# A change to a kernel

A Trainium2 kernel in Tile. Each change is traced through the code before it is run; then its result is given, and at the end why.

## The reference

~~~python
import numpy as np
import jax
import jax.numpy as jnp
def _softmax(x, axis=-1):
    return jax.nn.softmax(x, axis=axis)
def _gelu(x):
    return jax.nn.gelu(x, approximate=True)
def _silu(x):
    return jax.nn.silu(x)
def _sigmoid(x):
    return jax.nn.sigmoid(x)
def _layernorm(x, axis=-1, eps=1e-05):
    m = jnp.mean(x, axis=axis, keepdims=True)
    v = jnp.var(x, axis=axis, keepdims=True)
    return (x - m) / jnp.sqrt(v + eps)
def _scatter_add(tgt, idx, src, axis=0):
    return tgt.at[idx].add(src)
def _segment_sum(src, seg, n):
    return jax.ops.segment_sum(src, seg, n)
kernel_name = 'mk_gnn_resnorm_d1_gnn_r8_98109c'
def setup_inputs(seed: int=0):
    np.random.seed(seed)
    _w = jnp.asarray
    def _rec_inputs():
        import jax
        import jax.numpy as jnp
        _gk = jax.random.key(seed)
        x = -8.776e-05 + 1 * jax.random.normal(jax.random.fold_in(_gk, 1), (12500, 128), jnp.float32)
        src = jax.random.randint(jax.random.fold_in(_gk, 2), (400000,), 0, 12500, jnp.int32)
        dst = jnp.minimum((12500 * jax.random.uniform(jax.random.fold_in(_gk, 3), (400000,)) ** 2.0).astype(jnp.int32), 99999)
        _o = jnp.argsort(dst, stable=True)
        src = src[_o]
        dst = dst[_o]
        edge_weight = jax.random.uniform(jax.random.fold_in(_gk, 12), (400000,), jnp.float32, 0.0, 12)
        return (x, src, dst, edge_weight)
    x, src, dst, edge_weight = _rec_inputs()
    def _L0_gnn_setup():
        import jax, jax.numpy as jnp
        import numpy as np
        import math
        N_ATOMS = 5000
        HIDDEN = 128
        NUM_RBF = 50
        CUTOFF = 10.0
        N_EDGES = 80000
        key = jax.random.key(seed)
        ks = jax.random.split(key, 12)
        s = lambda fan_in: 1.0 / np.sqrt(fan_in)
        inp = {'h': jax.random.normal(ks[0], (N_ATOMS, HIDDEN), dtype=jnp.float32), 'edge_index': jax.random.randint(ks[1], (2, N_EDGES), 0, N_ATOMS, dtype=jnp.int64), 'distances': jax.random.uniform(ks[2], (N_EDGES,), dtype=jnp.float32) * 12.0, 'fw1': jax.random.uniform(ks[3], (NUM_RBF, HIDDEN), jnp.float32, -s(NUM_RBF), s(NUM_RBF)), 'fb1': jnp.zeros((HIDDEN,), jnp.float32), 'fw2': jax.random.uniform(ks[4], (HIDDEN, HIDDEN), jnp.float32, -s(HIDDEN), s(HIDDEN)), 'fb2': jnp.zeros((HIDDEN,), jnp.float32), 'pw': jax.random.uniform(ks[5], (HIDDEN, HIDDEN), jnp.float32, -s(HIDDEN), s(HIDDEN)), 'pb': jnp.zeros((HIDDEN,), jnp.float32), 'mw1': jax.random.uniform(ks[6], (HIDDEN, HIDDEN), jnp.float32, -s(HIDDEN), s(HIDDEN)), 'mb1': jnp.zeros((HIDDEN,), jnp.float32), 'mw2': jax.random.uniform(ks[7], (HIDDEN, HIDDEN), jnp.float32, -s(HIDDEN), s(HIDDEN)), 'mb2': jnp.zeros((HIDDEN,), jnp.float32)}
        return inp
    _L0_gnn_all = _L0_gnn_setup()
    _L0_gnn_in = {k: v for k, v in _L0_gnn_all.items() if k in ('fw1', 'fb1', 'fw2', 'fb2', 'pw', 'pb', 'mw1', 'mb1', 'mw2', 'mb2')}
    del _L0_gnn_all
    return {'x': x, 'src': src, 'dst': dst, 'edge_weight': edge_weight, 'L0_gnn_fw1': _L0_gnn_in['fw1'], 'L0_gnn_fb1': _L0_gnn_in['fb1'], 'L0_gnn_fw2': _L0_gnn_in['fw2'], 'L0_gnn_fb2': _L0_gnn_in['fb2'], 'L0_gnn_pw': _L0_gnn_in['pw'], 'L0_gnn_pb': _L0_gnn_in['pb'], 'L0_gnn_mw1': _L0_gnn_in['mw1'], 'L0_gnn_mb1': _L0_gnn_in['mb1'], 'L0_gnn_mw2': _L0_gnn_in['mw2'], 'L0_gnn_mb2': _L0_gnn_in['mb2']}
def reference(x, src, dst, edge_weight, L0_gnn_fw1, L0_gnn_fb1, L0_gnn_fw2, L0_gnn_fb2, L0_gnn_pw, L0_gnn_pb, L0_gnn_mw1, L0_gnn_mb1, L0_gnn_mw2, L0_gnn_mb2):
    import jax
    import jax.numpy as jnp
    def _L0_gnn_ref(h, edge_index, distances, fw1, fb1, fw2, fb2, pw, pb, mw1, mb1, mw2, mb2):
        import jax, jax.numpy as jnp
        import numpy as np
        import math
        N_ATOMS = 5000
        HIDDEN = 128
        NUM_RBF = 50
        CUTOFF = 10.0
        N_EDGES = 80000
        src, dst = (edge_index[0], edge_index[1])
        num_atoms = h.shape[0]
        width = CUTOFF / NUM_RBF * 0.5
        centers = jnp.linspace(0.0, CUTOFF, NUM_RBF)
        rbf = jnp.exp(-(distances[:, None] - centers) ** 2 / (2.0 * width * width))
        cut = 0.5 * (jnp.cos(jnp.pi * distances / CUTOFF) + 1.0) * (distances <= CUTOFF).astype(h.dtype)
        W = (jax.nn.silu(rbf @ fw1 + fb1) @ fw2 + fb2) * cut[:, None]
        messages = (h[src] @ pw + pb) * W
        agg = jax.ops.segment_sum(messages, dst, num_segments=num_atoms)
        return h + (jax.nn.silu(agg @ mw1 + mb1) @ mw2 + mb2)
    edge_index = jnp.stack([src, dst])
    x = _layernorm(x + _L0_gnn_ref(x, edge_index, edge_weight, L0_gnn_fw1, L0_gnn_fb1, L0_gnn_fw2, L0_gnn_fb2, L0_gnn_pw, L0_gnn_pb, L0_gnn_mw1, L0_gnn_mb1, L0_gnn_mw2, L0_gnn_mb2), axis=-1)
    return x
_drawn_inputs = setup_inputs
def setup_inputs(seed=0):
    import zlib
    import numpy as np
    out = dict(_drawn_inputs(seed))
    spreads = {'L0_gnn_fb1': (0.0, 0.8),
     'L0_gnn_fb2': (0.0, 0.346),
     'L0_gnn_pb': (0.0, 0.432),
     'L0_gnn_mb1': (0.0, 0.512),
     'L0_gnn_mb2': (0.0, 0.1)}
    factors = {'edge_weight': 4.688, 'L0_gnn_fw1': 8.0, 'L0_gnn_fw2': 7.36, 'L0_gnn_pw': 3.245}
    for name, (base, spread) in spreads.items():
        noise = np.random.default_rng([zlib.crc32(name.encode()), seed]).standard_normal(out[name].shape)
        drawn = base * np.exp(spread * noise) if base else spread * noise
        out[name] = jnp.asarray(drawn.astype(out[name].dtype))
    for name, factor in factors.items():
        out[name] = (out[name] * factor).astype(out[name].dtype)
    return out
~~~

## The kernel

This version passes the check below. Parts that the changes do not touch are left out, as marked.

~~~python
import math
from contextlib import ExitStack
import concourse.bass as bass
import concourse.tile as tile
from concourse import mybir
from concourse.bass import ds
from concourse.masks import make_identity
from concourse._compat import with_exitstack
F32 = mybir.dt.float32
BF16 = mybir.dt.bfloat16
I32 = mybir.dt.int32
AF = mybir.ActivationFunctionType
OP = mybir.AluOpType
AX = mybir.AxisListType
PSUM = bass.MemoryType.PSUM
DRAM = bass.MemoryType.DRAM
P = 128
CUTOFF = 10.0
NUM_RBF = 50
KR = NUM_RBF + 1
LN_EPS = 1e-5
W = 128
QT = 4
QE = QT * P
WS = 500
SB = 14
RB = 8
CAP = 160
QB = (0, 26, 54, 81, 109, 141)
NC_ = len(QB) - 1
NQ = QB[-1]
AHEAD = 3
GOT = 8
DONE = (0.162, 5)
NODES = 70
# ... lines 36 to 54 left out
):
    nc = tc.nc
    N, H = x.shape
    E = src.shape[0]
    R = E // (NC_ * P)
    NT = -(-N // P)
    NP = 2 * NQ
    MW = 2 * (NQ * QE + QE)
    assert H == P and E == NC_ * P * R and E % P == 0 and W <= N <= 1 << SB
    assert CAP <= R < 1 << (32 - RB - SB) and 2 * MW % P == 0
    width = CUTOFF / NUM_RBF * 0.5
    keep = ctx.enter_context(tc.tile_pool(name="keep", bufs=1))
    dram = ctx.enter_context(tc.tile_pool(name="dram", bufs=1, space=DRAM))
    work = ctx.enter_context(tc.tile_pool(name="work", bufs=2))
    ps = ctx.enter_context(tc.tile_pool(name="ps", bufs=2, space=PSUM))
    x_sb = {}
    def load_x(t0, name="x4", bufs=8):
        t = work.tile([P, 4, H], F32, name=name, bufs=bufs)
        node_dma(t0, t, x, False)
        x_sb[t0] = t
    def rows(t0, n=4):
        return [min(P, N - t * P) for t in range(t0, min(t0 + n, NT))]
    def alike(r):
        full = sum(1 for m in r if m == P)
        return [v for v in ((0, full, P), (full, len(r) - full, r[-1])) if v[1]]
    def node_dma(t0, sb, dr, store):
        for a, m, k in alike(rows(t0)):
            d = dr[(t0 + a) * P:(t0 + a) * P + m * k].rearrange("(t p) f -> p t f", p=k)
            s = sb[:k, a:a + m]
            nc.sync.dma_start(d, s) if store else nc.sync.dma_start(s, d)
    raw = {}
    def load_rows(c):
        raw[c] = []
        for name, ap, dt in (("r_d", edge_weight, I32), ("r_dst", dst, I32), ("r_src", src, I32)):
            t = work.tile([P, R], dt, name=name, bufs=2)
            v = ap[c * P * R:(c + 1) * P * R].rearrange("(r l) -> r l", r=P)
            nc.sync.dma_start(t, v if ap is not edge_weight else v.bitcast(I32))
            raw[c].append(t)
    order = ctx.enter_context(tc.manual_schedule())
    ident = keep.tile([P, P], F32, name="ident")
    make_identity(nc, ident)
    iota_i = keep.tile([P, WS], I32, name="iota_i")
    nc.gpsimd.iota(iota_i, pattern=[[1, WS]], base=0, channel_multiplier=0)
    part_i = keep.tile([P, 1], I32, name="part_i")
    nc.gpsimd.iota(part_i, pattern=[[0, 1]], base=0, channel_multiplier=1)
    zero_i = keep.tile([P, 2 * MW // (4 * P)], I32, name="zero_i")
    nc.gpsimd.memset(zero_i, 0)
    packed = dram.tile([2, MW], I32, name="packed")
    for k in range(4):
        nc.gpsimd.dma_start(packed.rearrange("s (k w) -> (s k) w", k=P // 2)
                            .rearrange("p (q w) -> p q w", q=4)[:, k], zero_i)
    aggT = keep.tile([P, N], F32, name="aggT")
    def clear(a, b):
        for n0 in range(a, b, 500):
            nc.gpsimd.memset(aggT[:, n0:min(n0 + 500, b)], 0.0)
    clear(0, 3500)
    def row(ap):
        return ap.rearrange("(o f) -> o f", o=1)
    def load(name, shape, ap, eng=nc.sync):
        t = keep.tile(shape, F32, name=name)
        eng.dma_start(t, ap)
        return t
    def load_bias(name, ap, eng=nc.sync):
        return load(name + "_f", [96, H], row(ap).to_broadcast([96, H]), eng)
    load_rows(0)
    pb_f = load_bias("pb", pb, nc.scalar)
    pw_sb = load("pw_sb", [H, H], pw, nc.scalar)
    for t0 in range(0, 24, 4):
        load_x(t0)
    w1_sb = keep.tile([P, H], F32, name="w1_sb")
    def load_weights():
        for p0 in (0, 64):
            nc.sync.dma_start(w1_sb[p0:p0 + NUM_RBF], fw1)
            nc.sync.dma_start(w1_sb[p0 + NUM_RBF:p0 + KR], row(fb1))
        return (load_bias("fb2", fb2), load_bias("mb1", mb1), load_bias("mb2", mb2),
                load("fw2_sb", [H, H], fw2), load("mw1_sb", [H, H], mw1),
                load("mw2_sb", [H, H], mw2))
    half_pi = keep.tile([P, 1], F32, name="half_pi")
    nc.vector.memset(half_pi, math.pi / 2)
    warm = keep.tile([P, 1], F32, name="warm")
    nc.scalar.copy(warm, half_pi)
    ones = keep.tile([P, P], F32, name="ones")
    nc.vector.memset(ones, 1.0)
    ones_b = keep.tile([96, QE], BF16, name="ones_b")
    nc.vector.memset(ones_b, 1.0)
    bias_b = {}
    for name in ("pb", "fb2", "mb1", "mb2"):
        bias_b[name] = keep.tile([96, 4, H], BF16, name=name + "_b")
        nc.vector.memset(bias_b[name], 0.0)
    took = keep.tile([P, NC_], F32, name="took")
    nc.vector.memset(took, 0.0)
    iota_n = keep.tile([P, WS], F32, name="iota_n")
    nc.vector.tensor_copy(iota_n, iota_i)
    part_f = keep.tile([P, 1], F32, name="part_f")
    nc.vector.tensor_copy(part_f, part_i)
    before = keep.tile([P, P], F32, name="before")
    nc.vector.tensor_scalar(before, iota_n[:, :P], part_f, None, op0=OP.is_gt)
    side_i = keep.tile([P, 1], I32, name="side_i")
    nc.vector.tensor_scalar(side_i, part_i, 1, None, op0=OP.bitwise_and)
    side = keep.tile([P, 1], F32, name="side")
    nc.vector.tensor_scalar(side, side_i, float(MW), None, op0=OP.mult)
    end = keep.tile([P, 1], F32, name="end")
    nc.vector.tensor_scalar(end, part_f, 2.0, float(2 * NQ * QE), op0=OP.mult, op1=OP.add)
    k_f = keep.tile([P, 1], F32, name="k_f")
    nc.vector.tensor_scalar(k_f, part_f, 64.0, -64.0, op0=OP.is_ge, op1=OP.mult)
    nc.vector.tensor_add(k_f, k_f, part_f)
    rbf_scale = keep.tile([P, 1], F32, name="rbf_scale")
    nc.vector.tensor_scalar(rbf_scale, k_f, float(NUM_RBF), None, op0=OP.is_lt)
    rbf_bias = keep.tile([P, 1], F32, name="rbf_bias")
    nc.vector.tensor_scalar(rbf_bias, k_f, -CUTOFF / (NUM_RBF - 1), rbf_scale,
                            op0=OP.mult, op1=OP.mult)
    def in_parts(name, t):
        b = bias_b[name]
        p = keep.tile([96, H], BF16, name=name + "_p")
        for k in range(3):
            nc.vector.tensor_copy(p, t)
            nc.vector.tensor_copy(b[32 * k:32 * k + 1],
                                  p[32 * k:32 * k + 1, None, :].to_broadcast([1, 4, H]))
            if k < 2:
                nc.vector.tensor_sub(t, t, p)
        return b
    def rows_times(to, lT, w, bias_b, r):
        for a, c, m in alike(r):
            nc.tensor.matmul(to[:m, a:a + c, :], ones_b[:, :m], bias_b[:, :c, :], start=True,
                             stop=False)
            for k in range(a, a + c):
                nc.tensor.matmul(to[:m, k, :], lT[:, k * P:k * P + m], w, start=False,
                                 stop=(k == a + c - 1))
    srci = keep.tile([P, NP, 2], I32, name="srci")
    cut = keep.tile([P, NP, 2], F32, name="cut")
    dl = keep.tile([P, NP, 2], F32, name="dl")
    base_i = keep.tile([1, NP], I32, name="base_i")
    cnt = keep.tile([P, NC_], F32, name="cnt")
    span = keep.tile([P, NC_], F32, name="span")
    run = keep.tile([P, 1], F32, name="run")
    bad_i = keep.tile([1, 1], I32, name="bad_i")
    late_f = keep.tile([P, NC_], F32, name="late_f")
    nc.vector.memset(late_f, 0.0)
    lim = keep.tile([64, NC_], F32, name="lim")
# ... lines 194 to 197 left out
    def done_to(p):
        return int(DONE[0] * max(p - DONE[1], 0) ** 2) - 1
    proj = dram.tile([N, H], F32, name="proj")
    near_d = dram.tile([NP, 2 * P], F32, name="near_d")
    def bank(tag, bufs=2):
        return ps.tile([P, 512], F32, name=tag, tag=tag, bufs=bufs)
    def twice_silu(ph, s, t):
        nc.scalar.activation(t, ph, AF.Tanh, scale=0.5)
        nc.vector.scalar_tensor_tensor(s, t, 1.0, ph, op0=OP.add, op1=OP.mult)
    def fold(to, d, tmp, tmp_i):
        nc.vector.tensor_scalar(tmp_i, d, 1.0 / (2 * CUTOFF), None, op0=OP.mult)
        nc.vector.scalar_tensor_tensor(to, tmp_i, -2 * CUTOFF, d, op0=OP.mult, op1=OP.add)
        nc.vector.scalar_tensor_tensor(to, to, -1.0, to, op0=OP.mult, op1=OP.max)
        nc.vector.tensor_scalar(tmp, to, -1.0, 2 * CUTOFF, op0=OP.mult, op1=OP.add)
        nc.vector.tensor_tensor(to, to, tmp, OP.min)
    def cosine(to):
        nc.scalar.activation(to, to, AF.Sin, bias=half_pi[:to.shape[0]], scale=-math.pi / CUTOFF)
    bits = (R - 1).bit_length()
    LB = RB + SB
    def rowed(dt, name, n=R, bufs=1):
        return work.tile([P, n], dt, name=name, bufs=bufs)
    def pack(c):
        if c + 1 < NC_:
            load_rows(c + 1)
        r_d, r_dst, r_src = raw[c]
        dma = nc.gpsimd if c == 0 else nc.sync
        first = work.tile([P, 1], F32, name="first")
        nc.vector.tensor_copy(first, r_dst[:, 0:1])
        drop = rowed(F32, "drop")
        nc.vector.tensor_scalar(drop, r_d.bitcast(F32), CUTOFF, None, op0=OP.is_gt)
        yield 0.6
        gone = rowed(F32, "gone")
        nc.vector.tensor_tensor_scan(gone, drop, drop, 0.0, op0=OP.add, op1=OP.max)
        yield 1.4
        nc.vector.tensor_scalar(cnt[:, c:c + 1], gone[:, R - 1:R], -1.0, float(R),
                                op0=OP.mult, op1=OP.add)
        step = rowed(I32, "step")
        nc.vector.scalar_tensor_tensor(step, drop, 0.0, gone, op0=OP.is_equal, op1=OP.mult)
        yield 0.9
        at = bank("ms")
        nc.tensor.matmul(at[:, 0:1], before, cnt[:, c:c + 1], start=True, stop=(c == 0))
        if c:
            nc.tensor.matmul(at[:, 0:1], ones, run, start=False, stop=True)
            nc.vector.tensor_add(run, run, cnt[:, c:c + 1])
        else:
            nc.vector.tensor_copy(run, cnt[:, 0:1])
        rel = rowed(I32, "rel")
        nc.vector.tensor_scalar(rel, r_dst, first, None, op0=OP.subtract)
        yield 0.6
        relc = rowed(F32, "drop")
        nc.vector.tensor_scalar(relc, rel, -127.5, None, op0=OP.add)
        yield 0.4
        nc.vector.tensor_reduce(span[:, c:c + 1], relc, AX.X, OP.max, apply_absolute_value=True)
        yield 0.7
        at_f = work.tile([P, 1], F32, name="at_f")
        nc.vector.tensor_scalar(at_f, at[:, 0:1], 2.0, end, op0=OP.mult, op1=OP.min)
        at_i = work.tile([P, 1], I32, name="at_i")
        nc.vector.tensor_add(at_i, at_f, side)
        yield 0.3
        nodes = rowed(I32, "nodes", bufs=2)
        nc.vector.scalar_tensor_tensor(nodes, rel, SB, r_src, op0=OP.logical_shift_left,
                                       op1=OP.bitwise_or)
        yield 0.7
        nc.vector.scalar_tensor_tensor(nodes, step, LB, nodes, op0=OP.logical_shift_left,
                                       op1=OP.bitwise_or)
        yield 0.7
        for b in range(bits):
# ... lines 265 to 269 left out
            yield 0.4
            m = go[:, k:n + k]
            if b < bits - 1:
                after = rowed(I32, "nodes", bufs=2)
                nc.vector.scalar_tensor_tensor(after[:, :n + k], go[:, :n + k], -1,
                                               nodes[:, :n + k], op0=OP.bitwise_xor,
                                               op1=OP.bitwise_and)
                yield 0.7
                nc.vector.copy_predicated(after[:, :n], m, nodes[:, k:n + k])
                nodes = after
            else:
                nc.vector.copy_predicated(nodes[:, :n], m, nodes[:, k:n + k])
            yield 0.7
            nc.vector.copy_predicated(r_d[:, :n], m, r_d[:, k:n + k])
            yield 0.7
        front = nodes[:, :CAP]
        to = rowed(I32, "to", CAP)
        nc.vector.tensor_scalar(to, front, SB, (1 << RB) - 1, op0=OP.logical_shift_right,
                                op1=OP.bitwise_and)
        nc.vector.tensor_scalar(to, to, first, None, op0=OP.add)
# ... lines 290 to 295 left out
        there = rowed(I32, "there", CAP)
        nc.vector.tensor_scalar(there, iota_n[:, :CAP], cnt[:, c:c + 1], -1.0,
                                op0=OP.is_lt, op1=OP.mult)
        line = work.tile([P, CAP, 2], I32, name="line", bufs=2)
        nc.vector.scalar_tensor_tensor(line[:, :, 0], both, 1 << 2 * SB, there,
                                       op0=OP.bitwise_or, op1=OP.bitwise_and)
        nc.vector.tensor_tensor(line[:, :, 1], r_d[:, :CAP], there, OP.bitwise_and)
        yield 0.6
        nc.gpsimd.indirect_dma_start(
            out=packed.rearrange("s (w o) -> (s w) o", o=1),
            out_offset=bass.IndirectOffsetOnAxis(ap=at_i[:, 0:1], axis=0),
            in_=line.rearrange("p e w -> p (e w)"), in_offset=None)
        if c == 0:
            clear(3500, N)
        yield -3
        p0, np_ = 2 * QB[c], 2 * (QB[c + 1] - QB[c])
        pair = work.tile([64, 2, 512], I32, name="pair", bufs=1)
        dma.dma_start(pair[:np_], packed[:, p0 * 512:(p0 + np_) * 512]
                          .rearrange("s (p w) -> p s w", w=512))
        yield -1
        def paired(dt, name):
            return work.tile([64, 256], dt, name=name, bufs=1)[:np_]
        length = paired(I32, "length")
        nc.vector.tensor_tensor(length, pair[:np_, 0, 1::2], pair[:np_, 1, 1::2], OP.bitwise_or)
        dma.dma_start(near_d[p0:p0 + np_], length.bitcast(F32))
        stored.add(c)
        two = paired(I32, "two")
        nc.vector.tensor_tensor(two, pair[:np_, 0, ::2], pair[:np_, 1, ::2], OP.bitwise_or)
        yield 0.7
        part = paired(I32, "part")
        nc.vector.tensor_scalar(part, two, SB, (1 << SB) - 1, op0=OP.logical_shift_right,
# ... lines 327 to 337 left out
        tp = bank("ms").rearrange("p (f j e) -> p f j e", f=4, j=2)
        def to_places(k, f, to):
            for j in range(2):
                nc.tensor.transpose(tp[:, k, j, :np_], f[:, j * P:(j + 1) * P], ident[:np_, :np_])
            nc.vector.tensor_copy(to[:, p0:p0 + np_, :].rearrange("p r j -> p j r"),
                                  tp[:, k, :, :np_])
        to_places(0, f_src, srci)
        part = paired(I32, "part")
        nc.vector.tensor_scalar(part, two, (1 << SB) - 1, None, op0=OP.bitwise_and)
        base = work.tile([64, 1], F32, name="base")[:np_]
        nc.vector.tensor_scalar(base, part[:, 0:1], float(N - W), None, op0=OP.min)
# ... lines 349 to 366 left out
        nc.vector.scalar_tensor_tensor(inside, f_dl, float(W), inside, op0=OP.is_lt, op1=OP.mult)
# ... lines 368 to 372 left out
        yield 0.5
    xT_of = {}
    def turn(t0):
        r = rows(t0)
        n = sum(r)
        xp = bank("pu")
        x4 = x_sb.pop(t0)
        for k, m in enumerate(r):
            nc.tensor.transpose(xp[:, k * P:k * P + m], x4[:m, k, :], ident[:m, :m])
        xT = work.tile([P, 4 * P], F32, name="xT", bufs=3)
        nc.scalar.copy(xT[:, :n], xp[:, :n])
        xT_of[t0] = xT
    def project(t0):
        r = rows(t0)
        h = bank("pa").rearrange("p (k f) -> p k f", k=4)
        rows_times(h, xT_of.pop(t0), pw_sb, bias_b["pb"], r)
        hp = work.tile([P, 4, H], F32, name="hp", bufs=3)
        for a, c, m in alike(r):
            nc.scalar.copy(hp[:m, a:a + c], h[:m, a:a + c])
        node_dma(t0, hp, proj, True)
    d_of, rbf_of, ph_of, t_of, s_of, pu_of, got_of, pa_of, hot_of = ({} for _ in range(9))
    def fetch(q, idx=None):
        got = work.tile([P, QT, H], F32, name="got", bufs=GOT)
        for j in range(QT):
            i = srci[:, 2 * q + j // 2, j % 2:j % 2 + 1] if idx is None else idx[:, j:j + 1]
            nc.gpsimd.indirect_dma_start(
                out=got[:, j, :], out_offset=None, in_=proj,
                in_offset=bass.IndirectOffsetOnAxis(ap=i, axis=0))
        got_of[q] = got
    def quads(o):
        return [q for q in (2 * o, 2 * o + 1) if q < NQ]
    def radial(o, lengths, eng=None):
        d = work.tile([P, QE], F32, name="d", bufs=3)
        for h, ap in enumerate(lengths):
            (eng or nc.sync).dma_start(d[h * 64:h * 64 + 64], ap.to_broadcast([64, QE]))
        d_of[o] = d, len(lengths)
    def radial_of(o, eng=None):
        if 2 * o < NQ:
            assert all(chunk_of(q) in stored for q in quads(o))
            radial(o, [near_d[2 * q:2 * q + 2].rearrange("(o p) e -> o (p e)", o=1)
                       for q in quads(o)], eng)
    def chunk_of(q):
        return max(c for c in range(NC_) if QB[c] <= q)
    def basis(o):
        d, n = d_of.pop(o)
        u = n * 64
        rbf = work.tile([P, QE], F32, name="rbf")
        nc.scalar.activation(rbf[:u], d[:u], AF.Square, bias=rbf_bias[:u], scale=rbf_scale[:u])
        nc.scalar.activation(rbf[:u], rbf[:u], AF.Exp, scale=-1.0 / (2.0 * width * width))
        rbf_of[o] = rbf, n
    def first(o):
        rbf, n = rbf_of.pop(o)
        ph = ps.tile([P, 2, QE], F32, name="ph", bufs=1)
        for h in range(n):
            p0 = h * 64
            nc.tensor.matmul(ph[:, h, :], w1_sb[p0:p0 + KR], rbf[p0:p0 + KR], start=True, stop=True)
        ph_of[o] = ph, n
    def tanh(o):
        ph, n = ph_of[o]
        t = work.tile([P, 2, QE], F32, name="t", bufs=1)
        nc.scalar.activation(t[:, :n], ph[:, :n], AF.Tanh, scale=0.5)
        t_of[o] = t
    def silu(o):
        ph, n = ph_of.pop(o)
        s = work.tile([P, 2, QE], F32, name="s")
        nc.vector.scalar_tensor_tensor(s[:, :n], t_of.pop(o)[:, :n], 1.0, ph[:, :n],
                                       op0=OP.add, op1=OP.mult)
        for h in range(n):
            s_of[2 * o + h] = s[:, h]
    def second(q):
        s = s_of.pop(q)
        pu = bank("pu")
        nc.tensor.matmul(pu, ones_b[:, :P], bias_b["fb2"].rearrange("k j f -> k (j f)"), start=True,
                         stop=False)
        for j in range(QT):
            nc.tensor.matmul(pu[:, j * H:(j + 1) * H], s[:, j * P:(j + 1) * P], fw2_h,
                             start=False, stop=(j == QT - 1))
        pu_of[q] = pu
    def message(q):
        msg = work.tile([P, QT, H], F32, name="msg")
        nc.vector.tensor_mul(msg, pu_of.pop(q).rearrange("p (j f) -> p j f", j=QT), got_of.pop(q))
        return msg
    def place(q):
        hot = work.tile([P, QT, W], F32, name="hot")
        for j in range(QT):
            at = 2 * q + j // 2, slice(j % 2, j % 2 + 1)
            nc.vector.tensor_scalar(hot[:, j, :], iota_n[:, :W], dl[:, at[0], at[1]],
                                    cut[:, at[0], at[1]], op0=OP.is_equal, op1=OP.mult)
        hot_of[q] = hot
    def sum_up(q, msg):
        hot = hot_of.pop(q)
        pa = bank("pa")
        for j in range(QT):
            k = j // 2
            nc.tensor.matmul(pa[:, k * W:(k + 1) * W], msg[:, j, :], hot[:, j, :],
                             start=(j % 2 == 0), stop=(j % 2 == 1))
        pa_of[q] = pa
    bases = {}
    def base_of(q, ks=(0, 1)):
        for k in ks:
            _, v = nc.values_load_multi_w_load_instructions(
                base_i[0:1, 2 * q + k:2 * q + k + 1], engines=[mybir.EngineType.DVE],
                min_val=0, max_val=N - W,
                skip_runtime_bounds_check_because="bases are destinations, and at most N - W")
            bases[q, k] = v[0]
    def add(q):
        pa = pa_of.pop(q)
        for k in range(2):
            to = aggT[:, ds(bases.pop((q, k)), W)]
            nc.vector.tensor_add(to, to, pa[:, k * W:(k + 1) * W])
    late = {}
    z_of, zs_of, st_of = {}, {}, {}
    def node_first(t0):
        n = sum(rows(t0))
        pz = bank("ms")
        nc.tensor.matmul(pz[:, :n], bias_b["mb1"][:, 0, :], ones_b[:, :n], start=True, stop=False)
        nc.tensor.matmul(pz[:, :n], mw1_sb, aggT[:, t0 * P:t0 * P + n], start=False, stop=True)
        t = work.tile([P, QE], F32, name="zt", tag="xT", bufs=3)
        nc.scalar.activation(t[:, :n], pz[:, :n], AF.Tanh, scale=0.5)
        z_of[t0] = pz, t
    def node_silu(t0):
        n = sum(rows(t0))
        pz, t = z_of.pop(t0)
        s = work.tile([P, QE], F32, name="zs", tag="hp", bufs=3)
        nc.vector.scalar_tensor_tensor(s[:, :n], t[:, :n], 1.0, pz[:, :n], op0=OP.add, op1=OP.mult)
        zs_of[t0] = s
    def node_second(t0, st, tag="pu"):
        r = rows(t0)
        y = x_sb[t0]
        py = bank(tag).rearrange("p (k f) -> p k f", k=4)
        rows_times(py, zs_of.pop(t0), late["mw2"], bias_b["mb2"], r)
        for a, c, m in alike(r):
            nc.vector.scalar_tensor_tensor(y[:m, a:a + c], y[:m, a:a + c], 2.0, py[:m, a:a + c],
                                           op0=OP.mult, op1=OP.add)
        for k, m in enumerate(r):
            nc.vector.bn_stats(st[:m, k, :], y[:m, k, :])
    def scales(st, n):
        def tmp(name, dt=F32):
            return work.tile([P, 16], dt, name=name, bufs=1)[:, :n]
        def sts(o, a, v, b, op0, op1):
            nc.vector.scalar_tensor_tensor(o, a, v, b, op0=op0, op1=op1)
# ... lines 514 to 521 left out
        nc.vector.tensor_scalar(g_i, v.bitcast(I32), 1, None, op0=OP.logical_shift_right)
        nc.vector.tensor_scalar(g_i, g_i, -1.0, float(0x5f3759df), op0=OP.mult, op1=OP.add)
        r, by = (work.tile([P, 16], F32, name=k, bufs=2)[:, :n] for k in ("rs", "by"))
# ... lines 525 to 532 left out
    def normalize(t0, rs, by, both=False):
        y = x_sb.pop(t0)
        for k, m in enumerate(rows(t0)):
            if both and k:
                nc.vector.tensor_scalar(y[:m, k, :], y[:m, k, :], rs[:m, k:k + 1], by[:m, k:k + 1],
                                        op0=OP.mult, op1=OP.add)
            else:
                nc.scalar.activation(y[:m, k, :], y[:m, k, :], AF.Identity, bias=by[:m, k:k + 1],
                                     scale=rs[:m, k:k + 1])
        node_dma(t0, y, out, True)
    ready = []
    def scaled(group, st):
        rs, by = scales(st, sum(len(rows(t)) for t in group))
        ready.extend((t, rs[:, t - group[0]:], by[:, t - group[0]:]) for t in group)
    def statistics():
        st = work.tile([P, 16, 6], F32, name="st")
        nc.vector.memset(st, 0.0)
        return st
    def finish(these, st=None, have=()):
        for t0 in these[:4]:
# ... lines 553 to 559 left out
        for k, t0 in enumerate(every):
# ... lines 561 to 578 left out
    for t0 in range(0, NT, 4):
# ... lines 580 to 587 left out
    def nodes(q):
        if ready:
            normalize(*ready.pop(0))
        for k, t0 in enumerate(early + last):
            if begin[t0] - 8 == q:
                load_x(t0)
            if begin[t0] == q:
                node_first(t0)
            if begin[t0] + 1 == q:
                node_silu(t0)
            if begin[t0] + 2 == q:
                if k % 4 == 0 or t0 in last:
                    st_of[0] = statistics()
                node_second(t0, st_of[0][:, k % 4 * 4 if t0 in early else 0:], "ms")
                if t0 in early and (k % 4 == 3 or k + 1 == len(early)):
                    scaled(early[k // 4 * 4:k + 1], st_of[0])
        if q == NQ - 4:
            for t0 in range(0, NT, 4):
                if t0 not in begin:
                    load_x(t0)
    st_of = {}
    def count():
        miss = keep.tile([P, 4], F32, name="miss")
# ... lines 611 to 622 left out
    stored = set()
    chunks = [pack(c) for c in range(NC_)]
    rest = [0] * NC_
    todo = list(range(NC_))
    def advance(c, us):
        while us > 0:
            v = next(chunks[c], None)
            if v is None:
                todo.remove(c)
                break
            if v < 0:
                rest[c] = -v
                break
            us -= v
        return us
    in_parts("pb", pb_f)
    tiles = list(range(0, NT, 4))
    turn(tiles[0])
    turn(tiles[1])
    at_t = 0.0
    weights = None
    for k, t0 in enumerate(tiles):
        if k + 6 < len(tiles):
            load_x(tiles[k + 6])
        if k == 4:
            weights = load_weights()
        project(t0)
        if k + 2 < len(tiles):
            turn(tiles[k + 2])
        t = 1.9 * (k + 1)
        while at_t < t:
            c = 0 if not rest[0] else 1
            v = next(chunks[c])
            if v < 0:
                rest[c] = -v
            else:
                at_t += 1.15 * v
    fb2_f, mb1_f, mb2_f, fw2_sb, mw1_sb, mw2_sb = weights
    rest[0] = 0
    assert not rest[1]
    advance(0, 0.1)
    fw2_h = keep.tile([H, H], F32, name="fw2_h")
    nc.vector.tensor_scalar(fw2_h, fw2_sb, 0.5, None, op0=OP.mult)
    advance(0, 1.15)
    for o in range(2):
        radial_of(o, nc.gpsimd)
    for q in range(AHEAD):
        fetch(q)
    for o in range(2, 4):
        radial_of(o)
    while 0 in todo:
        advance(0, 1.0)
    basis(0)
    first(0)
    in_parts("fb2", fb2_f)
# ... lines 678 to 685 left out
    for q in range(NQ):
        nodes(q)
        if q + AHEAD < NQ:
            assert min(todo, default=NC_) > chunk_of(q + AHEAD)
            fetch(q + AHEAD)
        if q % 2 == 0:
            radial_of(q // 2 + 4)
            if 2 * (q // 2 + 1) < NQ:
                tanh(q // 2 + 1)
        else:
# ... lines 696 to 712 left out
        left = 1.3 if q % 2 == 0 else 2.5
        for c in list(todo[:2]):
            if rest[c]:
                rest[c] -= 1
            elif left > 0:
                left = advance(c, left)
        if not todo and "mw2" not in late:
            late["mw2"] = mw2_h = keep.tile([H, H], F32, name="mw2_h")
# ... lines 721 to 730 left out
    with tc.If(total > 0):
        nc.vector.memset(aggT, 0.0)
        def again(e0, seen):
            def column(ap, dt, name):
                t = work.tile([P, QT], dt, name=name, bufs=1)
                nc.sync.dma_start(t, ap[ds(e0, QE)].rearrange("(j p) -> p j", p=P))
                return t
# ... lines 738 to 740 left out
            loc = work.tile([P, QT], F32, name="loc", bufs=1)
            nc.vector.tensor_copy(loc, loc_i)
            wgt = work.tile([P, QT], F32, name="wgt", bufs=1)
            near = work.tile([P, QT], F32, name="near", bufs=1)
# ... lines 745 to 747 left out
            fold(wgt, lengths, work.tile([P, QT], F32, name="fold_f", bufs=1),
                 work.tile([P, QT], I32, name="fold_i", bufs=1))
# ... lines 750 to 758 left out
            u = work.tile([P, QT, H], F32, name="msg")
# ... lines 760 to 762 left out
            msg = work.tile([P, QT, H], F32, name="msg")
            nc.vector.tensor_mul(msg, u, got_of.pop(-2))
            for n0 in range(0, N, WS):
                n = min(WS, N - n0)
                at = work.tile([P, QT], F32, name="at")
                nc.vector.tensor_scalar(at, loc, float(-n0), None, op0=OP.add)
                pa = bank("pa")
                for j in range(QT):
                    hot = work.tile([P, WS], F32, name="hot_all", tag="d", bufs=3)
# ... lines 772 to 781 left out
_INS = ["x", "src", "dst", "edge_weight", "L0_gnn_fw1", "L0_gnn_fb1", "L0_gnn_fw2", "L0_gnn_fb2",
        "L0_gnn_pw", "L0_gnn_pb", "L0_gnn_mw1", "L0_gnn_mb1", "L0_gnn_mw2", "L0_gnn_mb2"]
def kernel(**inputs):
# ... lines 785 to 791 left out
    for name in _INS:
        a = _np.ascontiguousarray(inputs[name])
        arrays[f"in_{name}_dram"] = a
        args.append(nc.dram_tensor(f"in_{name}_dram", a.shape, _mybir.dt.from_np(a.dtype), kind="ExternalInput").ap())
    shape = tuple(_np.shape(inputs["x"]))
    args.append(nc.dram_tensor("out_0_dram", shape, _mybir.dt.float32, kind="ExternalOutput").ap())
# ... lines 798 to 802 left out
~~~

## The check

Each version is built for the chip and then run in the instruction-level simulator with its race detector on. The run must end, and the outputs must be finite and agree with the reference within bounds. A version can fail by a data race, a semaphore race, a deadlock, NaN or inf, wrong values, a read of memory that it has not written, or a refusal by the build. The simulator fills memory that was never written with NaN and refuses most reads of bytes that still belong to an earlier tile. Tile gives a tile its slot at its first write; tiles of one tag take their slots in the order in which the code first writes them, while other ready work may be reordered; a deadlock over slots is found when the kernel is built.

## Change 1, to the kernel above

~~~diff
--- before.py
+++ after.py
@@ -25,11 +25,13 @@
 WS = 500
 SB = 14
 RB = 8
-CAP = 160
-QB = (0, 26, 54, 81, 109, 141)
+ROWS = (250, 450, 550, 625, 625, 625)
+CAPS = (80, 128, 160, 160, 160, 160)
+QB = (0, 10, 30, 54, 81, 109, 141)
 NC_ = len(QB) - 1
 NQ = QB[-1]
 AHEAD = 3
+FROM_X = 6
 GOT = 8
 DONE = (0.162, 5)
 NODES = 70
@@ -56,12 +58,14 @@
     nc = tc.nc
     N, H = x.shape
     E = src.shape[0]
-    R = E // (NC_ * P)
+    R_MAX = max(ROWS)
     NT = -(-N // P)
     NP = 2 * NQ
     MW = 2 * (NQ * QE + QE)
-    assert H == P and E == NC_ * P * R and E % P == 0 and W <= N <= 1 << SB
-    assert CAP <= R < 1 << (32 - RB - SB) and 2 * MW % P == 0
+    CLEAR = (0, 128 * P, 384 * P, MW)
+    assert H == P and E == P * sum(ROWS) and E % P == 0 and W <= N <= 1 << SB
+    assert R_MAX < 1 << (32 - RB - SB) and MW % P == 0 and len(CAPS) == len(ROWS) == NC_
+    assert all(cap <= r for cap, r in zip(CAPS, ROWS))
     width = CUTOFF / NUM_RBF * 0.5
     keep = ctx.enter_context(tc.tile_pool(name="keep", bufs=1))
     dram = ctx.enter_context(tc.tile_pool(name="dram", bufs=1, space=DRAM))
@@ -86,8 +90,8 @@
     def load_rows(c):
         raw[c] = []
         for name, ap, dt in (("r_d", edge_weight, I32), ("r_dst", dst, I32), ("r_src", src, I32)):
-            t = work.tile([P, R], dt, name=name, bufs=2)
-            v = ap[c * P * R:(c + 1) * P * R].rearrange("(r l) -> r l", r=P)
+            t = work.tile([P, R_MAX], dt, name=name, bufs=2)[:, :ROWS[c]]
+            v = ap[P * sum(ROWS[:c]):P * sum(ROWS[:c + 1])].rearrange("(r l) -> r l", r=P)
             nc.sync.dma_start(t, v if ap is not edge_weight else v.bitcast(I32))
             raw[c].append(t)
     order = ctx.enter_context(tc.manual_schedule())
@@ -97,17 +101,22 @@
     nc.gpsimd.iota(iota_i, pattern=[[1, WS]], base=0, channel_multiplier=0)
     part_i = keep.tile([P, 1], I32, name="part_i")
     nc.gpsimd.iota(part_i, pattern=[[0, 1]], base=0, channel_multiplier=1)
-    zero_i = keep.tile([P, 2 * MW // (4 * P)], I32, name="zero_i")
+    zero_i = keep.tile([P, 376], I32, name="zero_i")
     nc.gpsimd.memset(zero_i, 0)
-    packed = dram.tile([2, MW], I32, name="packed")
-    for k in range(4):
-        nc.gpsimd.dma_start(packed.rearrange("s (k w) -> (s k) w", k=P // 2)
-                            .rearrange("p (q w) -> p q w", q=4)[:, k], zero_i)
+    packed = dram.tile([3, MW], I32, name="packed")
+    def clear_packed(k, eng):
+        a, b = CLEAR[k:k + 2]
+        for i in range(3):
+            v = packed[i, a:b].rearrange("(p w) -> p w", p=P)
+            for w0 in range(0, (b - a) // P, 376):
+                n = min(376, (b - a) // P - w0)
+                eng.dma_start(v[:, w0:w0 + n], zero_i[:, :n])
+    clear_packed(0, nc.gpsimd)
     aggT = keep.tile([P, N], F32, name="aggT")
     def clear(a, b):
         for n0 in range(a, b, 500):
             nc.gpsimd.memset(aggT[:, n0:min(n0 + 500, b)], 0.0)
-    clear(0, 3500)
+    clear(0, N)
     def row(ap):
         return ap.rearrange("(o f) -> o f", o=1)
     def load(name, shape, ap, eng=nc.sync):
@@ -149,10 +158,12 @@
     nc.vector.tensor_copy(part_f, part_i)
     before = keep.tile([P, P], F32, name="before")
     nc.vector.tensor_scalar(before, iota_n[:, :P], part_f, None, op0=OP.is_gt)
-    side_i = keep.tile([P, 1], I32, name="side_i")
-    nc.vector.tensor_scalar(side_i, part_i, 1, None, op0=OP.bitwise_and)
+    third = keep.tile([P, 1], F32, name="third")
+    nc.vector.tensor_scalar(third, part_f, -1.0, 1.0 / 3, op0=OP.add, op1=OP.mult)
+    nc.vector.tensor_scalar(third, third, float(1 << 23), float(-1 << 23), op0=OP.add, op1=OP.add)
     side = keep.tile([P, 1], F32, name="side")
-    nc.vector.tensor_scalar(side, side_i, float(MW), None, op0=OP.mult)
+    nc.vector.scalar_tensor_tensor(side, third, -3.0, part_f, op0=OP.mult, op1=OP.add)
+    nc.vector.tensor_scalar(side, side, float(MW), None, op0=OP.mult)
     end = keep.tile([P, 1], F32, name="end")
     nc.vector.tensor_scalar(end, part_f, 2.0, float(2 * NQ * QE), op0=OP.mult, op1=OP.add)
     k_f = keep.tile([P, 1], F32, name="k_f")
@@ -212,28 +223,34 @@
         nc.vector.tensor_tensor(to, to, tmp, OP.min)
     def cosine(to):
         nc.scalar.activation(to, to, AF.Sin, bias=half_pi[:to.shape[0]], scale=-math.pi / CUTOFF)
-    bits = (R - 1).bit_length()
     LB = RB + SB
-    def rowed(dt, name, n=R, bufs=1):
-        return work.tile([P, n], dt, name=name, bufs=bufs)
+    def one(n):
+        return 0.07 + 0.0012 * n
+    def two_a_cycle(n):
+        return 0.07 + 0.00072 * n
     def pack(c):
-        if c + 1 < NC_:
+        if 0 < c < NC_ - 1:
             load_rows(c + 1)
+        R, CAP = ROWS[c], CAPS[c]
+        bits = (R - 1).bit_length()
+        def rowed(dt, name, n=R, bufs=1):
+            return work.tile([P, max(n, R_MAX) if n == R else max(CAPS)], dt, name=name,
+                             bufs=bufs)[:, :n]
         r_d, r_dst, r_src = raw[c]
         dma = nc.gpsimd if c == 0 else nc.sync
         first = work.tile([P, 1], F32, name="first")
         nc.vector.tensor_copy(first, r_dst[:, 0:1])
         drop = rowed(F32, "drop")
         nc.vector.tensor_scalar(drop, r_d.bitcast(F32), CUTOFF, None, op0=OP.is_gt)
-        yield 0.6
+        yield two_a_cycle(R) + 0.1
         gone = rowed(F32, "gone")
         nc.vector.tensor_tensor_scan(gone, drop, drop, 0.0, op0=OP.add, op1=OP.max)
-        yield 1.4
+        yield one(2 * R)
         nc.vector.tensor_scalar(cnt[:, c:c + 1], gone[:, R - 1:R], -1.0, float(R),
                                 op0=OP.mult, op1=OP.add)
         step = rowed(I32, "step")
         nc.vector.scalar_tensor_tensor(step, drop, 0.0, gone, op0=OP.is_equal, op1=OP.mult)
-        yield 0.9
+        yield one(R) + 0.1
         at = bank("ms")
         nc.tensor.matmul(at[:, 0:1], before, cnt[:, c:c + 1], start=True, stop=(c == 0))
         if c:
@@ -243,45 +260,45 @@
             nc.vector.tensor_copy(run, cnt[:, 0:1])
         rel = rowed(I32, "rel")
         nc.vector.tensor_scalar(rel, r_dst, first, None, op0=OP.subtract)
-        yield 0.6
+        yield two_a_cycle(R)
         relc = rowed(F32, "drop")
         nc.vector.tensor_scalar(relc, rel, -127.5, None, op0=OP.add)
-        yield 0.4
+        yield two_a_cycle(R)
         nc.vector.tensor_reduce(span[:, c:c + 1], relc, AX.X, OP.max, apply_absolute_value=True)
-        yield 0.7
+        yield one(R)
         at_f = work.tile([P, 1], F32, name="at_f")
         nc.vector.tensor_scalar(at_f, at[:, 0:1], 2.0, end, op0=OP.mult, op1=OP.min)
         at_i = work.tile([P, 1], I32, name="at_i")
         nc.vector.tensor_add(at_i, at_f, side)
-        yield 0.3
+        yield 0.4
         nodes = rowed(I32, "nodes", bufs=2)
         nc.vector.scalar_tensor_tensor(nodes, rel, SB, r_src, op0=OP.logical_shift_left,
                                        op1=OP.bitwise_or)
-        yield 0.7
+        yield one(R)
         nc.vector.scalar_tensor_tensor(nodes, step, LB, nodes, op0=OP.logical_shift_left,
                                        op1=OP.bitwise_or)
-        yield 0.7
+        yield one(R)
         for b in range(bits):
             k = 1 << b
             n = min(R - k, CAP + sum(1 << j for j in range(b + 1, bits)))
             go = rowed(I32, "go")
             nc.vector.tensor_scalar(go[:, :n + k], nodes[:, :n + k], 31 - LB - b, 31,
                                     op0=OP.logical_shift_left, op1=OP.arith_shift_right)
-            yield 0.4
+            yield two_a_cycle(n + k)
             m = go[:, k:n + k]
             if b < bits - 1:
                 after = rowed(I32, "nodes", bufs=2)
                 nc.vector.scalar_tensor_tensor(after[:, :n + k], go[:, :n + k], -1,
                                                nodes[:, :n + k], op0=OP.bitwise_xor,
                                                op1=OP.bitwise_and)
-                yield 0.7
+                yield one(n + k)
                 nc.vector.copy_predicated(after[:, :n], m, nodes[:, k:n + k])
                 nodes = after
             else:
                 nc.vector.copy_predicated(nodes[:, :n], m, nodes[:, k:n + k])
-            yield 0.7
+            yield one(n)
             nc.vector.copy_predicated(r_d[:, :n], m, r_d[:, k:n + k])
-            yield 0.7
+            yield one(n)
         front = nodes[:, :CAP]
         to = rowed(I32, "to", CAP)
         nc.vector.tensor_scalar(to, front, SB, (1 << RB) - 1, op0=OP.logical_shift_right,
@@ -296,7 +313,7 @@
         there = rowed(I32, "there", CAP)
         nc.vector.tensor_scalar(there, iota_n[:, :CAP], cnt[:, c:c + 1], -1.0,
                                 op0=OP.is_lt, op1=OP.mult)
-        line = work.tile([P, CAP, 2], I32, name="line", bufs=2)
+        line = work.tile([P, max(CAPS), 2], I32, name="line", bufs=2)[:, :CAP]
         nc.vector.scalar_tensor_tensor(line[:, :, 0], both, 1 << 2 * SB, there,
                                        op0=OP.bitwise_or, op1=OP.bitwise_and)
         nc.vector.tensor_tensor(line[:, :, 1], r_d[:, :CAP], there, OP.bitwise_and)
@@ -305,22 +322,25 @@
             out=packed.rearrange("s (w o) -> (s w) o", o=1),
             out_offset=bass.IndirectOffsetOnAxis(ap=at_i[:, 0:1], axis=0),
             in_=line.rearrange("p e w -> p (e w)"), in_offset=None)
-        if c == 0:
-            clear(3500, N)
-        yield -3
+        if c == 1:
+            clear_packed(2, nc.sync)
+        if c:
+            yield -3
         p0, np_ = 2 * QB[c], 2 * (QB[c + 1] - QB[c])
-        pair = work.tile([64, 2, 512], I32, name="pair", bufs=1)
+        pair = work.tile([64, 3, 512], I32, name="pair", bufs=1)
         dma.dma_start(pair[:np_], packed[:, p0 * 512:(p0 + np_) * 512]
                           .rearrange("s (p w) -> p s w", w=512))
         yield -1
         def paired(dt, name):
             return work.tile([64, 256], dt, name=name, bufs=1)[:np_]
         length = paired(I32, "length")
-        nc.vector.tensor_tensor(length, pair[:np_, 0, 1::2], pair[:np_, 1, 1::2], OP.bitwise_or)
+        nc.vector.tensor_tensor(pair[:np_, 0], pair[:np_, 0], pair[:np_, 1], OP.bitwise_or)
+        yield 0.6
+        nc.vector.tensor_tensor(length, pair[:np_, 0, 1::2], pair[:np_, 2, 1::2], OP.bitwise_or)
         dma.dma_start(near_d[p0:p0 + np_], length.bitcast(F32))
         stored.add(c)
         two = paired(I32, "two")
-        nc.vector.tensor_tensor(two, pair[:np_, 0, ::2], pair[:np_, 1, ::2], OP.bitwise_or)
+        nc.vector.tensor_tensor(two, pair[:np_, 0, ::2], pair[:np_, 2, ::2], OP.bitwise_or)
         yield 0.7
         part = paired(I32, "part")
         nc.vector.tensor_scalar(part, two, SB, (1 << SB) - 1, op0=OP.logical_shift_right,
@@ -342,6 +362,9 @@
             nc.vector.tensor_copy(to[:, p0:p0 + np_, :].rearrange("p r j -> p j r"),
                                   tp[:, k, :, :np_])
         to_places(0, f_src, srci)
+        if c == 0:
+            for q in range(FROM_X):
+                fetch(q, table=x)
         part = paired(I32, "part")
         nc.vector.tensor_scalar(part, two, (1 << SB) - 1, None, op0=OP.bitwise_and)
         base = work.tile([64, 1], F32, name="base")[:np_]
@@ -372,11 +395,12 @@
         to_places(2, f_cut, cut)
         yield 0.5
     xT_of = {}
-    def turn(t0):
-        r = rows(t0)
+    def turn(t0, x4=None):
+        r = [P] * 4 if x4 is not None else rows(t0)
         n = sum(r)
         xp = bank("pu")
-        x4 = x_sb.pop(t0)
+        if x4 is None:
+            x4 = x_sb.pop(t0)
         for k, m in enumerate(r):
             nc.tensor.transpose(xp[:, k * P:k * P + m], x4[:m, k, :], ident[:m, :m])
         xT = work.tile([P, 4 * P], F32, name="xT", bufs=3)
@@ -390,13 +414,18 @@
         for a, c, m in alike(r):
             nc.scalar.copy(hp[:m, a:a + c], h[:m, a:a + c])
         node_dma(t0, hp, proj, True)
+    def multiply(q):
+        turn("got", got_of[q])
+        h = bank("pa").rearrange("p (k f) -> p k f", k=4)
+        rows_times(h, xT_of.pop("got"), pw_sb, bias_b["pb"], [P] * 4)
+        nc.scalar.copy(got_of[q], h)
     d_of, rbf_of, ph_of, t_of, s_of, pu_of, got_of, pa_of, hot_of = ({} for _ in range(9))
-    def fetch(q, idx=None):
+    def fetch(q, idx=None, table=None):
         got = work.tile([P, QT, H], F32, name="got", bufs=GOT)
         for j in range(QT):
             i = srci[:, 2 * q + j // 2, j % 2:j % 2 + 1] if idx is None else idx[:, j:j + 1]
             nc.gpsimd.indirect_dma_start(
-                out=got[:, j, :], out_offset=None, in_=proj,
+                out=got[:, j, :], out_offset=None, in_=proj if table is None else table,
                 in_offset=bass.IndirectOffsetOnAxis(ap=i, axis=0))
         got_of[q] = got
     def quads(o):
@@ -406,11 +435,15 @@
         for h, ap in enumerate(lengths):
             (eng or nc.sync).dma_start(d[h * 64:h * 64 + 64], ap.to_broadcast([64, QE]))
         d_of[o] = d, len(lengths)
-    def radial_of(o, eng=None):
-        if 2 * o < NQ:
-            assert all(chunk_of(q) in stored for q in quads(o))
+    next_o = [0]
+    def radials(to):
+        while next_o[0] < min(to, -(-NQ // 2)):
+            o = next_o[0]
+            if not all(chunk_of(q) in stored for q in quads(o)):
+                break
             radial(o, [near_d[2 * q:2 * q + 2].rearrange("(o p) e -> o (p e)", o=1)
-                       for q in quads(o)], eng)
+                       for q in quads(o)])
+            next_o[0] += 1
     def chunk_of(q):
         return max(c for c in range(NC_) if QB[c] <= q)
     def basis(o):
@@ -635,46 +668,54 @@
                 break
             us -= v
         return us
+    tiles = list(range(0, NT, 4))
+    clock = 5.5
+    awake = [0.0] * NC_
+    while clock < 7.5:
+        clock += next(chunks[0])
     in_parts("pb", pb_f)
-    tiles = list(range(0, NT, 4))
+    clock += 3.5
     turn(tiles[0])
     turn(tiles[1])
-    at_t = 0.0
-    weights = None
     for k, t0 in enumerate(tiles):
         if k + 6 < len(tiles):
             load_x(tiles[k + 6])
         if k == 4:
-            weights = load_weights()
+            fb2_f, mb1_f, mb2_f, fw2_sb, mw1_sb, mw2_sb = load_weights()
+        if k == 3:
+            load_rows(1)
+        if k == 14:
+            radials(3)
+            in_parts("fb2", fb2_f)
+            fw2_h = keep.tile([H, H], F32, name="fw2_h")
+            nc.vector.tensor_scalar(fw2_h, fw2_sb, 0.5, None, op0=OP.mult)
+            clock += 3.0
+        if k == 20:
+            clear_packed(1, nc.sync)
         project(t0)
         if k + 2 < len(tiles):
             turn(tiles[k + 2])
-        t = 1.9 * (k + 1)
-        while at_t < t:
-            c = 0 if not rest[0] else 1
-            v = next(chunks[c])
-            if v < 0:
-                rest[c] = -v
+        if k in (16, 18, 21, 23):
+            multiply((16, 18, 21, 23).index(k))
+        pe = 14.0 + 2.0 * k
+        while clock < pe:
+            c = next((c for c in todo[:2] if awake[c] <= clock), None)
+            if c is None:
+                clock = min(awake[c] for c in todo[:2])
+                continue
+            v = next(chunks[c], None)
+            if v is None:
+                todo.remove(c)
+            elif v < 0:
+                awake[c] = clock + (9.0 if c == 0 else 5.0)
             else:
-                at_t += 1.15 * v
-    fb2_f, mb1_f, mb2_f, fw2_sb, mw1_sb, mw2_sb = weights
-    rest[0] = 0
-    assert not rest[1]
-    advance(0, 0.1)
-    fw2_h = keep.tile([H, H], F32, name="fw2_h")
-    nc.vector.tensor_scalar(fw2_h, fw2_sb, 0.5, None, op0=OP.mult)
-    advance(0, 1.15)
-    for o in range(2):
-        radial_of(o, nc.gpsimd)
-    for q in range(AHEAD):
+                clock += v
+    assert not todo or todo[0] == 1
+    rest[1] = max(0, math.ceil((awake[1] - clock) / 4))
+    for q in range(FROM_X, GOT):
         fetch(q)
-    for o in range(2, 4):
-        radial_of(o)
-    while 0 in todo:
-        advance(0, 1.0)
     basis(0)
     first(0)
-    in_parts("fb2", fb2_f)
     tanh(0)
     silu(0)
     basis(1)
@@ -685,11 +726,13 @@
     total = None
     for q in range(NQ):
         nodes(q)
-        if q + AHEAD < NQ:
+        if 4 <= q + 3 < FROM_X:
+            multiply(q + 3)
+        if GOT <= q + AHEAD < NQ:
             assert min(todo, default=NC_) > chunk_of(q + AHEAD)
             fetch(q + AHEAD)
+        radials(q // 2 + 5)
         if q % 2 == 0:
-            radial_of(q // 2 + 4)
             if 2 * (q // 2 + 1) < NQ:
                 tanh(q // 2 + 1)
         else:
@@ -710,7 +753,7 @@
             add(q - 1)
         if q % 2 == 0 and 2 * (q // 2 + 1) < NQ:
             silu(q // 2 + 1)
-        left = 1.3 if q % 2 == 0 else 2.5
+        left = 4.0 if q < 10 else 1.5 if q % 2 == 0 else 2.9
         for c in list(todo[:2]):
             if rest[c]:
                 rest[c] -= 1
~~~

### Trace

1. The diff, hunk by hunk.
 - Constants: six chunks with rows of ROWS edges, CAPS per chunk, a new QB, FROM_X = 6.
 - MW = 2 * (141 * 512 + 512) = 145408. CLEAR = (0, 16384, 49152, 145408).
 - load_rows: slices of [P, 625] tiles.
 - packed: [3, MW], cleared in three stages. aggT is cleared all at once.
 - side: now meant to be p mod 3, built through `third`.
 - pack: per-chunk R, CAP and bits, new yields, a clear of stage 2 at c == 1, and `pair` with three planes ORed in two steps.
 - fetch from x for six quads, and multiply, which projects them in `got`.
 - radials with a counter. The prologue runs on a modelled clock, with load_rows(1) at k == 3 and clear 1 at k == 20.
 - Main loop: multiply for quads 4 and 5, fetches from quad 8, new budgets.

2. Shapes. sum(ROWS) = 3125 and 3125 * 128 = 400000 = E. (145408 - 49152) / 128 = 752 = 2 * 376, so the pieces of 376 cover the last range. 16384 / 128 = 128 and 32768 / 128 = 256 are single pieces. The clears cover all three planes.

3. How full is each region? Lengths run over 0 to 56.3, so about 17.8 % are kept. Kept edges end near 5688, 15926, 28438, 42657, 56876 and 71095 after chunks 0 to 5. QB * 512 = 5120, 15360, 27648, 41472, 55808, 72192. The places of chunks 0 to 4 are filled before `pair` reads them; the last places of chunk 5, past 71095, stay empty. Chunk 0 writes to about word 11500, below 16384. Chunk 1 writes to about 31900, below 49152. Both fit their clears.

4. Does clear 1 precede chunk 1's scatter in program order? The clock is about 11 after `clock += 3.5`. Chunk 0 reaches its scatter near 23. Chunk 1 then needs about 24 of its own, chunk 0's second half takes a few, and k == 14 adds 3. That gives about 53 to 55, against pe = 52 at k = 19. It is narrow, but the scatter appears to fall in or after k = 20, where the clear has been issued.

5. Does load_rows(1) precede chunk 1's first step? It stands at k == 3, where pe becomes 20. Chunk 1 starts only when chunk 0 sleeps, near 23. Closed.

6. `side` by hand. `third` is (p - 1) * (1/3), then `float(1 << 23)` is added and taken off, to round to an integer.
 - p = 1: 0 + 8388608 gives 0. side 1.
 - p = 2: 0.333 rounds to 0. side 2.
 - p = 3: 0.667 rounds to 1. side 3 - 3 = 0.
 - p = 127: 42 exactly. side 1.
 - p = 0: -0.3333 + 8388608 = 8388607.667. This lies below 2^23, where fp32 values stand 0.5 apart. The nearest is 8388607.5, and subtraction leaves -0.5.
 So side = -3 * -0.5 + 0 = 1.5, times MW = 218112. The Trainium skill's VectorE page gives the compute as fp32, so the intermediate rounds this way. Partition 0 of every chunk gets the wrong offset.

7. Where does partition 0 go? The flat word is 218112 + 2 * start.
 - Chunk 0: plane 1, word 72704.
 - Chunk 1: plane 1, about word 84080.
 Both lie in 49152..MW, and `clear_packed(2, nc.sync)`, issued after chunk 1's scatter, wipes them.
 - Chunk 2: 249964, plane 1, word 104556, edge place 52278. No later clear covers it.
 - Chunk 3: 274988, plane 1, word 129580, edge place 64790.
 - Chunks 4 and 5: 303426 and 331864, plane 2, at words 12610 and 41048, already read.
 All are below 3 * MW = 436224, so the scatter itself stays in bounds.

8. Who reads the strays? Place 52278 is in quad 102, part of chunk 4 (81..109). Place 64790 is in quad 126, part of chunk 5. Chunk 4's plane 1 lines start every three rows, about 333 places apart, and each overwrites 160. A stray of 98 edges is fully covered only about one time in five. For chunk 3's 111 edges it is about one in seven. Otherwise real strays remain in plane 1 under real edges of planes 0 and 2.

9. What does the OR give? `nc.vector.tensor_tensor(pair[:np_, 0], pair[:np_, 0], pair[:np_, 1], OP.bitwise_or)` merges two valid words. For lengths, one in [1, 2) has exponent field 127 and one in [2, 8) has 128 or 129. 127 | 128 = 255: NaN (or inf). About a tenth of kept lengths are in [1, 2) and four fifths at or above 2, so several NaNs among dozens of collisions are near certain. An exponent of 126 ORed with 128 gives 254, whose square overflows to inf in basis(). These bits go out by `dma.dma_start(near_d[p0:p0 + np_], length.bitcast(F32))` and come back as `d`.
 For the word beside it, two sources below 12500 ORed reach 12500 or more about a quarter of the time. `fetch` would then index proj past its 12500 rows, unless an unprinted line clamps. That comes after the NaN store.

10. Could the fallback hide this? `with tc.If(total > 0)` recomputes aggT; `took` beside `cnt` suggests that lost edges are counted. count is partly left out, as is the use of `took`. Even if it fires, it runs after the main loop. If it does not fire, missing edges and NaN reach the output.

11. Tails. CAP 80 against three rows of about 133 kept edges: the line of row p ends before row p + 3. Row 126 of chunk 0 can reach chunk 1's start, but chunk 1's scatter is later and overlaps the same `packed`, so its data land last.

12. got. fetch of quads 0..5 and then 6, 7 fills eight slots. The first reuse is fetch(8) at q = 5, after quad 0's message. `nc.scalar.copy(got_of[q], h)` reads PSUM and writes fp32 SBUF after the transposes that read got, which is legal. Quads 0..3 are multiplied in the prologue, quad 4 at q = 1 and quad 5 at q = 2, before their messages.

13. radials. `d` has three slots. radials(3) takes them all, and orders 3 and 4 wait on basis(0) and basis(1), issued earlier. No cycle.

14. Weighing. The certain fault is side(0) = 1.5, on every schedule. Its first visible effect depends on the ORed words of chunk 4: NaN lengths stored and then used, ahead of an out-of-range gather or a plain mismatch. The forecast is NaN or inf, with out-of-bounds and wrong values next.

Verdict before the run: it produces NaN or inf (chance of passing: 10 in 100).

### Result

The version produced NaN or inf.

~~~text
NonfiniteError: length_3560 has 6 nan elements, 0.04185267857142857%
~~~

## Trying a fix

Steps 6 to 9 found this fault. The six NaNs in `length_3560` are 0.04185 % of 14336 elements, which is 56 rows of 256, so chunk 4 (quads 81 to 109), where step 8 puts the stray at place 52278.

~~~diff
--- before.py
+++ after.py
@@ -161,5 +161,5 @@
     third = keep.tile([P, 1], F32, name="third")
     nc.vector.tensor_scalar(third, part_f, -1.0, 1.0 / 3, op0=OP.add, op1=OP.mult)
-    nc.vector.tensor_scalar(third, third, float(1 << 23), float(-1 << 23), op0=OP.add, op1=OP.add)
+    nc.vector.tensor_scalar(third, third, float(3 << 22), float(-3 << 22), op0=OP.add, op1=OP.add)
     side = keep.tile([P, 1], F32, name="side")
     nc.vector.scalar_tensor_tensor(side, third, -3.0, part_f, op0=OP.mult, op1=OP.add)
~~~

All 128 sums now stay near 12582912, where fp32 values stand 1 apart. Partition 0 gives 12582911.667, which rounds to 12582912, so `third` and `side` are 0; the other partitions keep their planes. No slot or instruction is added. The remaining risk is a second fault that the NaN hid, chiefly `clear_packed(1, nc.sync)` falling after chunk 1's scatter. The printed yields alone do not settle that, but left-out yields likely push the scatter past k = 19. Chance of passing: 82 in 100.

The patched version passed the check.

The pass confirms that moving the constant to 1.5 * 2^23 closes the fault, with the three planes and the staged clears kept; the patched version was not run on a chip. The patch cures the fault and gives nothing up. The pass agrees with the clear of stage 1 coming before chunk 1's scatter, but does not prove it: the lines that decide when the fallback recomputes `aggT` are left out, and the fallback could make up for lost edges. The forecast's "likely push the scatter past k = 19" was a guess at left-out yields.

## Why change 1 failed

The deciding rule is fp32 spacing: 0.5 just below 2^23, 1 from there to 2^24. The Trainium skill's VectorE page gives the compute as fp32. Adding 2^23 therefore is sure to round to an integer only where the value added is not negative, and p - 1 is negative in partition 0 alone. Before the change, `side` came from `bitwise_and` of `part_i` with 1, with nothing to round. A chip would misplace the same rows (not run).

The trace in hindsight. Step 6 decided it: "subtraction leaves -0.5". Steps 7 to 9 carried it to quad 102 in chunk 4 and to exponent 255; these deciding steps hold.

Step 4 rests on estimated clock values ("about 53 to 55") and on partly unprinted lines of `pack`. The patched version keeps that schedule, so its result agrees with that order without proving it. Step 10 guesses at count and `took`, which the result does not test. The out-of-range gather of step 9 was never reported. Its cause, the stray rows, is gone in the patched version, since `side` there is 0 in partition 0.

To carry over. When a float is rounded to an integer by adding and subtracting a large constant, work the negative inputs that are not integers by hand. With 2^23 the sum with a negative input falls into a binade with spacing 0.5, while 1.5 * 2^23 keeps spacing 1 on both sides for inputs below 2^22 in size.
